# A change to a kernel

A Trainium2 kernel in raw Bass. Each change is traced through the code before it is run; then its result is given, and at the end why.

## The inputs

From the reference program:

~~~python
kernel_name = 'mk_perceiver_d2_seqx_r2_9aad09'
~~~

The reference program's inputs, by name, type and shape:

~~~text
x: float32 [16, 64, 512]
ctx_512: float32 [16, 1601, 256]
L0_xattn_Wq: float32 [512, 512]
L0_xattn_bq: float32 [512]
L0_xattn_Wk: float32 [256, 512]
L0_xattn_bk: float32 [512]
L0_xattn_Wv: float32 [256, 512]
L0_xattn_bv: float32 [512]
L0_xattn_Wo: float32 [512, 512]
L0_xattn_bo: float32 [512]
L0_attn_W_logA: float32 [16, 1, 32]
L0_attn_b_logA: float32 [16, 1]
L0_attn_W_XBC: float32 [16, 160, 32]
L0_attn_b_XBC: float32 [16, 160]
L0_attn_W_gate: float32 [16, 32, 32]
L0_attn_b_gate: float32 [16, 32]
L0_attn_W_out: float32 [512, 512]
L0_attn_b_out: float32 [512]
L0_ffn_router_w: float32 [16, 512]
L0_ffn_router_b: float32 [16]
L0_ffn_w1: float32 [2048, 512]
L0_ffn_b1: float32 [2048]
L0_ffn_w2: float32 [512, 2048]
L0_ffn_b2: float32 [512]
L1_xattn_Wq: float32 [512, 512]
L1_xattn_bq: float32 [512]
L1_xattn_Wk: float32 [256, 512]
L1_xattn_bk: float32 [512]
L1_xattn_Wv: float32 [256, 512]
L1_xattn_bv: float32 [512]
L1_attn_Wq: float32 [512, 64]
L1_attn_Wk: float32 [512, 64]
L1_attn_Wv: float32 [512, 512]
L1_ffn_w_gate: float32 [1536, 512]
L1_ffn_w_up: float32 [1536, 512]
L1_ffn_w_down: float32 [512, 1536]
~~~

## The kernel

This version passes the check below. Parts that the changes do not touch are left out, as marked.

~~~python
from contextlib import ExitStack
import numpy as np
import concourse.bass as bass
from concourse import mybir
F32 = mybir.dt.float32
BF16 = mybir.dt.bfloat16
I16 = mybir.dt.int16
U16 = mybir.dt.uint16
ALU = mybir.AluOpType
ACT = mybir.ActivationFunctionType
AX = mybir.AxisListType.X
P = 128
B, L, D = 16, 64, 512
TOK = B * L
NT = TOK // P
# ... lines 16 to 24 left out
QW = 401
# ... lines 26 to 30 left out
ROWS = P // NROW
WKW = (2 * NROW - 1) * ROWS
def turned(c):
    return c * NROW // 4
EPS = 1e-5
ROUND = 12582912.0
BARRED = 1e38
FAR = -3.0e38
QMAX = 32767.0
class Kit:
# ... lines 41 to 47 stand in the diff
        self.w2 = nc.dram_tensor("ffn_w2_parts", (P, 2, NB, D), BF16, kind="Internal").ap()
        self.queries = nc.dram_tensor("q_rows", (B, P // 4, 4 * 2 * KD * L), BF16, kind="Internal").ap()
        self.scratch = {n: nc.dram_tensor(f"parts_{n}", (P, 2, WCOLS), BF16, kind="Internal").ap()
                        for n in Dequant.MATRICES}
    def sb(self, ctx, name, shape, dt=F32):
        return ctx.enter_context(self.nc.sbuf_tensor(name, shape, dt))
    def ps(self, ctx, name, shape, dt=F32):
        return ctx.enter_context(self.nc.psum_tensor(name, shape, dt))
# ... lines 56 to 68 stand in the diff
            pe.matmul(bank[:, 0:2 * P], pattern[:, 0:P], pattern, start=True, stop=True)
    def clear_semaphores(self):
# ... lines 71 to 73 left out
class Norm:
    def __init__(self, k, ctx, name, x, ident, banks, xT, loaded=None, xhat=None, split=None, home=None):
# ... lines 76 to 86 stand in the diff
            self.rstd = home[:, 8 * NT:9 * NT].rearrange("p (t n) -> p t n", t=NT)
            self.small = home[:, 9 * NT:13 * NT].rearrange("p (a t) -> p a t", a=4)
        self.xhat = k.sb(ctx, name + "_xhat", [P, NT, D]) if xhat is None else xhat
        self.s_stats = k.sem(ctx, name + "_stats_done")
        self.s_var = k.sem(ctx, name + "_var_done")
        self.s_root = k.sem(ctx, name + "_root_done")
        self.s_hat = k.sem(ctx, name + "_xhat_done")
# ... lines 94 to 109 stand in the diff
        ve, root, r, u = (self.small[:, n, :] for n in range(4))
        dve.tensor_scalar(ve, self.meanvar[:, :, 1], EPS, None, ALU.add).then_inc(self.s_var, 1)
        dve.wait_ge(self.s_root, 1)
        dve.reciprocal(r, root).then_inc(self.s_var, 1)
        dve.wait_ge(self.s_var, 2)
        dve.tensor_tensor(u, r, r, ALU.mult).then_inc(self.s_var, 1)
        dve.wait_ge(self.s_var, 3)
        dve.tensor_tensor(u, u, ve, ALU.mult).then_inc(self.s_var, 1)
        dve.wait_ge(self.s_var, 4)
        dve.tensor_scalar(u, u, -0.5, 1.5, ALU.mult, ALU.add).then_inc(self.s_var, 1)
        dve.wait_ge(self.s_var, 5)
        dve.tensor_tensor(self.rstd[:, :, 0], r, u, ALU.mult).then_inc(self.s_var, 1)
        dve.wait_ge(self.s_var, 6)
    def hat_on_vector(self, dve, tiles):
        for t in tiles:
            dve.tensor_scalar(self.xhat[:, t, :], self.x[:, t, :], self.meanvar[:, t, 0:1],
                              self.rstd[:, t, :], ALU.subtract, ALU.mult).then_inc(self.s_hat, 1)
# ... lines 127 to 129 left out
    def turn_on_tensor(self, pe, t, ready=None):
# ... lines 131 to 133 left out
        for j in range(KD):
            last = pe.transpose(self.banks[t % len(self.banks)][:, j * P:(j + 1) * P],
                                self.xhat[:, t, j * P:(j + 1) * P], self.ident[:])
        last.then_inc(self.s_turned, 1)
    def on_scalar(self, nc, act):
        self.root_on_scalar(nc, act)
# ... lines 140 to 145 stand in the diff
        act.wait_ge(self.s_turned, t + 1)
        for dst in (self.xT,) if self.split is None else (self.xT, self.split[0]):
# ... lines 148 to 156 left out
class SharedNorm(Norm):
    HALF = NT // 2
    BY_SCALAR = (2, 4, 6)
# ... lines 160 to 167 stand in the diff
        eng.wait_ge(self.s_xT, sum(t < tiles for t in self.BY_SCALAR))
        eng.wait_ge(self.s_xT_dve, sum(t < tiles for t in self.BY_VECTOR))
    def turn_on_tensor(self, pe, t):
# ... lines 171 to 176 left out
        for j in range(KD):
            last = pe.transpose(self.banks[t % len(self.banks)][:, j * P:(j + 1) * P],
# ... lines 179 to 187 stand in the diff
            act.wait_ge(self.s_turned, t + 1)
# ... lines 189 to 198 stand in the diff
                            self.banks[t % len(self.banks)][:].rearrange("p (j n) -> p j n", j=KD)).then_inc(self.s_xT_dve, 1)
PROJ = []
# ... lines 201 to 205 left out
NPROJ = len(PROJ)
# ... lines 207 to 216 left out
def batch_plan(b):
    slots = []
    for p in range(NPAIR if b < B else 4):
        steps = [("proj", n) for n in range(*SLICES[p])] if b < B - 1 else []
        if b == B - 1:
            steps.append(("tile", p - 1) if p else ("bias", 0))
        if 2 <= NPAIR * b + p < NPAIR * B + 2:
# ... lines 224 to 226 left out
        if b == B and p == 3:
# ... lines 228 to 230 left out
PLANS = [batch_plan(b) for b in range(B + 1)]
RING_BASE = [NPROJ]
for _plan in PLANS:
    RING_BASE.append(RING_BASE[-1] + sum(1 for s in _plan for e in s if e[0] != "pv"))
def ring_events(b, p):
    g = RING_BASE[b] + sum(1 for s in PLANS[b][:p] for e in s if e[0] != "pv")
    groups = 0
    for e in PLANS[b][p]:
        if e[0] == "pv":
            yield e, None, False
        else:
            yield e, g, groups == EXP_AFTER and b < B
# ... lines 243 to 246 left out
def cross0_batches(k, ident, tri, low, qT, wk, wv, bk, catT, bvT, wo):
    nc, d = k.nc, k.d
    with ExitStack() as ctx:
# ... lines 250 to 261 left out
        last = kT[:, 0].rearrange("p s m n -> p (s m n)").bitcast(F32)
# ... lines 263 to 270 left out
        home_x = k.x
# ... lines 272 to 286 left out
        scores = score[:].rearrange("p (c n) -> p c n", c=4)[:, :, 0:QW]
        ring = [k.ps(ctx, f"x0_ring{n}", [P, 512]) for n in range(RING)]
        pv = k.ps(ctx, "x0_pv", [P, 512])
        s_x = [k.sem(ctx, f"q0_x_in{n}") for n in range(2)]
# ... lines 291 to 303 left out
        norm = Norm(k, ctx, "q0", x, ident, quarter[0:2], xT, lambda t: (s_x[t // 4], 16), xhat=x, home=norm_home)
# ... lines 305 to 310 stand in the diff
        set_ph = k.sem(ctx, "x0_prob_pad_set")
# ... lines 312 to 315 left out
        ring_free = k.sem(ctx, "x0_ring_free")
# ... lines 317 to 331 left out
        x_done = k.sem(ctx, "o0_x_done")
        block = ctx.enter_context(nc.Block())
        ctxT = d["ctxT"].rearrange("b (j p) n -> p b j n", p=P)
        PAIRS = NPAIR * B
        LAST = PAIRS - NPAIR
        OUTS = [next(g for e, g, _ in ring_events(b + 1, 2) if e[0] == "out") for b in range(B)]
        OUT = OUTS[B - 2]
        BIAS = next(g for e, g, _ in ring_events(B - 1, 0) if e[0] == "bias")
# ... lines 340 to 342 left out
        def _(sp):
            def load_chunk(b, c, ready):
                if b >= B:
# ... lines 346 to 350 left out
            def load_queries(b, free):
                if b >= B:
# ... lines 353 to 359 left out
            for n in range(2):
                sp.dma_start(x[:, 4 * n:4 * n + 4, :], xv[:, 4 * n:4 * n + 4, :]).then_inc(s_x[n], 16)
# ... lines 362 to 426 left out
        def _(pool):
# ... lines 428 to 496 left out
        def _(pe):
# ... lines 498 to 622 left out
        def _(act):
            def project_hi(n, par, g):
                kind, c, m = PROJ[n]
                act.wait_ge(ring_full, g + 1)
                if kind == "K":
                    n0, w = QW * c, QUARTERS[c][1]
                    nc.scalar.activation(kT[:, par, 0, m, n0:n0 + w], ring[g % RING][:, 0:w], ACT.Identity,
                                         bias=bk[:, KD * turned(c) + m:KD * turned(c) + m + 1]).then_inc(hi_done, 1)
# ... lines 631 to 634 left out
            def exps(g):
# ... lines 636 to 638 left out
                nc.scalar.activation(prob[:, g % 2, :].rearrange("p (c n) -> p c n", n=QW), scores, ACT.Exp,
                                     bias=nmax[:, g % 2:g % 2 + 1],
# ... lines 641 to 652 left out
            for b, plan in enumerate(PLANS):
                for p in range(len(plan)):
# ... lines 655 to 657 left out
                    for e, g, vector in ring_events(b, p):
# ... lines 659 to 668 left out
                        if e[0] == "out":
                            act.wait_ge(hi_done, g)
                            act.wait_ge(ring_full, g + 1)
                            nc.scalar.copy(shares_of[e[1] == B - 1], ring[g % RING][:, 4 * L:8 * L]).then_inc(hi_done, 1)
                            continue
                        if vector or e[0] in ("tile", "bias"):
# ... lines 675 to 680 left out
        def _(dve):
# ... lines 682 to 685 left out
            def project_hi(n, par, g):
                kind, c, m = PROJ[n]
                dve.wait_ge(ring_full, g + 1)
                if kind == "K":
                    n0, w = QW * c, QUARTERS[c][1]
                    dve.tensor_scalar(kT[:, par, 0, m, n0:n0 + w], ring[g % RING][:, 0:w],
                                      bk[:, KD * turned(c) + m:KD * turned(c) + m + 1], None, ALU.add).then_inc(hi_done, 1)
# ... lines 693 to 696 left out
            def project_lo(n, par, g):
                kind, c, m = PROJ[n]
                dve.wait_ge(hi_done, g + 1)
                if kind == "K":
                    n0, w = QW * c, QUARTERS[c][1]
                    dve.scalar_tensor_tensor(
                        kT[:, par, 1, m, n0:n0 + w], ring[g % RING][:, 0:w],
                        bk[:, KD * turned(c) + m:KD * turned(c) + m + 1],
                        kT[:, par, 0, m, n0:n0 + w], ALU.add, ALU.subtract).then_inc(ring_free, 1)
                else:
                    kw = PTILES[m][1]
                    dve.tensor_tensor(v[0:kw, par, m, :, 1, :],
                                      ring[g % RING][0:kw, :].rearrange("p (h d) -> p h d", h=H),
                                      v[0:kw, par, m, :, 0, :], ALU.subtract).then_inc(ring_free, 1)
# ... lines 711 to 713 left out
            def residual(t):
                dve.wait_ge(x_in[t >= X_EARLY], 16 * (X_EARLY if t < X_EARLY else NT - X_EARLY))
                if t < NT - 1:
                    dve.wait_ge(ring_free, next(g for e, g, _ in ring_events(B - 1, t + 1) if e[0] == "tile") + 1)
# ... lines 718 to 724 stand in the diff
                dve.wait_ge(pv_done, g + 1)
                dve.tensor_reduce(sums_of[g >= LAST][:, g % NPAIR, :], pv[:, 0:2 * L].rearrange("p (s q) -> p q s", s=2), AX,
                                  ALU.add).then_inc(sum_done, 1)
# ... lines 728 to 737 left out
            dve.tensor_tensor(fold[:], half[:, :, 0, :], half[:, :, 1, :], ALU.add).then_inc(fold_set, 1)
# ... lines 739 to 746 left out
            for n, (m, c) in enumerate(qgroups):
                dve.wait_ge(s_q, n + 1)
                dve.tensor_scalar(qf[:, n % 2, :], quarter[2 + n % 2], bq[:, m:m + 1], float(DH) ** -0.5,
                                  ALU.add, ALU.mult).then_inc(s_qf, 1)
# ... lines 751 to 763 left out
            for b, plan in enumerate(PLANS):
                for p in range(len(plan)):
                    pair = NPAIR * b + p
                    if b < B:
                        dve.wait_ge(s_done, pair + 1)
                        dve.tensor_reduce(nmax[:, pair % 2:pair % 2 + 1], scores, mybir.AxisListType.XY, ALU.max,
# ... lines 770 to 772 left out
                    if b == B and p == 0:
                        low_of_last()
                    if b == B and p < 3:
                        for t in ((0, 1, 2), (3,), (4,))[p]:
                            residual(t)
                    for e, g, vector in ring_events(b, p):
# ... lines 779 to 782 left out
                        elif e[0] == "out":
                            dve.wait_ge(hi_done, g + 1)
                            dve.tensor_tensor(catT[:, :, L * e[1]:L * e[1] + L],
                                              ring[g % RING][:, 0:4 * L].rearrange("p (n q) -> p n q", n=4),
                                              shares_of[e[1] == B - 1].rearrange("p (n q) -> p n q", n=4), ALU.mult).then_inc(ring_free, 1)
                        elif e[0] in ("tile", "bias"):
                            t = e[1]
                            if e[0] == "bias":
# ... lines 791 to 796 stand in the diff
                                to, to_add = bo, bo
                            for n, done in ((0, hi_done), (D // 2, ring_free)):
                                w = slice(n, n + D // 2)
                                dve.tensor_tensor(to[:, w], ring[g % RING][:, w], to_add[:, w], ALU.add).then_inc(done, 1)
                    if b < B:
                        inverse(pair)
# ... lines 803 to 809 stand in the diff
XA = P + 4
SETS = (6, 0, 2)
def state_space(k, ident, tri, x):
    nc, d = k.nc, k.d
    with ExitStack() as ctx:
# ... lines 815 to 860 left out
        s_x = k.sem(ctx, "m_x_full")
# ... lines 862 to 874 left out
        s_yg = k.sem(ctx, "m_yg_done")
# ... lines 876 to 881 stand in the diff
        steps = [(w, g, c) for w in range(2) for g in range(KD) for c in range(2)]
# ... lines 883 to 888 left out
        def _(pool):
# ... lines 890 to 893 left out
            for i in range(16):
# ... lines 895 to 898 left out
                pool.tensor_tensor(fw_parts[:, u, 0], fw[:, u], zero[:].broadcast_to([P, 1024]), ALU.add).then_inc(s_fhi, 1)
# ... lines 900 to 902 left out
        def _(sp):
# ... lines 904 to 930 left out
            for i in range(16):
                for h, done in ((0, s_fhi), (1, s_flo)):
                    sp.wait_ge(done, i + 1)
# ... lines 934 to 944 left out
        def _(pe):
# ... lines 946 to 1036 left out
        def _(act):
# ... lines 1038 to 1060 left out
        def _(dve):
            norm.on_vector(dve)
            dve.wait_ge(s_w, 16 * 6)
            for t in range(NT):
                dve.wait_ge(s_x, t + 1)
                if t >= 2:
                    dve.wait_ge(s_xn, t - 1)
                dve.tensor_tensor(xb[:, t % 2, :].rearrange("p (b g n) -> p b g n", b=2, g=2), projected(t)[:, :, :, 0:P],
                                  bX[:].rearrange("p (b g n) -> p b g n", b=2, g=2), ALU.add).then_inc(s_xb, 1)
                dve.tensor_tensor(la[:, t, :].rearrange("p (b g n) -> p b g n", b=2, g=2), projected(t)[:, :, :, P:XA],
                                  bA[:].rearrange("p (b g n) -> p b g n", b=2, g=2), ALU.add).then_inc(s_la, 1)
# ... lines 1072 to 1076 left out
            dve.tensor_scalar(barred[:], tri[:].unsqueeze(1).broadcast_to([P, 4, P]), -BARRED, BARRED,
                              ALU.mult, ALU.add).then_inc(s_bar, 1)
            dve.wait_ge(s_c, 1)
            for n in range(2):
# ... lines 1081 to 1091 left out
                dve.tensor_scalar(minus3[part_rows, c], cum3[part_rows, c], -1.0, None, ALU.mult).then_inc(s_cumT, 1)
            dve.wait_ge(s_b, 16 * 5)
            for n in range(2 * KD):
                dve.wait_ge(s_g, n + 1)
                dve.tensor_scalar(gT[:, n // 2, 512 * (n % 2):512 * (n % 2) + 512], banks[4 + n % 2],
                                  bG[:, n // 2:n // 2 + 1], None, ALU.add).then_inc(s_gT, 1)
            def gated(n):
                t, g = units[n]
                dve.wait_ge(s_y, n + 1)
                dve.tensor_tensor(yg[:, g, t * P:(t + 1) * P], banks[6 + n % 2][:, 0:P],
                                  gT[:, g, t * P:(t + 1) * P], ALU.mult).then_inc(s_yg, 1)
            def mixed(n):
# ... lines 1104 to 1107 left out
                for r in range(2):
                    last = dve.tensor_tensor(mix[:, n % 2, r::2, :], dec[:, n % 2, r::2, :],
                                             banks[2 + 2 * (n % 2) + r][:, 0:2 * P].rearrange("p (a i) -> p a i", a=2),
                                             ALU.mult)
                last.then_inc(s_mix, 1)
            for n, (t, g) in enumerate(units):
# ... lines 1114 to 1116 left out
                if 4 <= n < 4 + NT:
                    dve.tensor_tensor(x[:, n - 4, :], x[:, n - 4, :], bO[:], ALU.add).then_inc(s_xo, 1)
# ... lines 1119 to 1128 stand in the diff
TOPK = NB // 4
MASKED = 3
def block_ffn(k, ident, x, wqk, bqk):
    nc, d = k.nc, k.d
    with ExitStack() as ctx:
        h = k.sb(ctx, "f_h", [P, 2, NB, TOK], BF16)
        early = h[:, 0].rearrange("p a n -> p (a n)").bitcast(F32)
        xhat = early[:, 0:NT * D].rearrange("p (t n) -> p t n", t=NT)
# ... lines 1137 to 1175 left out
        s_hhi = k.sem(ctx, "f_h_hi_done")
        s_hlo = k.sem(ctx, "f_h_lo_done")
# ... lines 1178 to 1183 stand in the diff
        norm = Norm(k, ctx, "f", x, ident, banks[0:2], xT, xhat=xhat, split=(xs[:, 0], xs[:, 1]))
        block = ctx.enter_context(nc.Block())
# ... lines 1186 to 1192 left out
        def _(sp):
# ... lines 1194 to 1210 left out
        def _(pool):
            pool.memset(lower[:], 1.0).then_inc(s_set, 1)
            pool.wait_ge(s_set, 1)
            pool.affine_select(out=lower[:], in_=lower[:], compare_op=ALU.is_ge, fill=0.0, base=-1,
# ... lines 1215 to 1222 left out
        def _(pe):
# ... lines 1224 to 1306 left out
        def _(act):
# ... lines 1308 to 1316 left out
            for n, (blk, c) in enumerate(groups):
# ... lines 1318 to 1320 left out
                nc.scalar.activation(masked[:, n % MASKED, :], hidden_banks[n % 6][:], ACT.Relu,
                                     bias=b1[:, blk:blk + 1]).then_inc(s_masked, 1)
# ... lines 1323 to 1336 left out
        def _(dve):
# ... lines 1338 to 1346 left out
            def softmax(c):
# ... lines 1348 to 1360 left out
                dve.tensor_tensor(p, p, wide(s[:, 2]), ALU.mult).then_inc(s_v[c], 1)
# ... lines 1362 to 1366 left out
            def below(c):
                dve.wait_ge(s_v[c], 7)
                dve.tensor_tensor(beats[:, 1], beats[:, 0], lower[:].unsqueeze(1).broadcast_to([P, 4, NB, NB]),
                                  ALU.mult).then_inc(s_v[c], 1)
            def beaten(c):
                dve.wait_ge(s_v[c], 8)
                dve.tensor_reduce(rank[:, 0, tiles(c), :], beats[:, 1], AX, ALU.add).then_inc(s_v[c], 1)
            def beating(c):
                dve.wait_ge(s_v[c], 8)
                dve.tensor_reduce(rank[:, 1, tiles(c), :], beats[:, 1].rearrange("p t i j -> p t j i"), AX,
                                  ALU.add).then_inc(s_v[c], 1)
            def masked_of(c):
# ... lines 1379 to 1383 left out
                dve.scalar_tensor_tensor(mask[:, tiles(c), :], rank[:, 2, tiles(c), :], float(NB - 1 - TOPK),
                                         order[:].broadcast_to([P, 4, NB]), ALU.add, ALU.is_lt).then_inc(s_v[c], 1)
            def turned_mask(c):
                dve.wait_ge(s_mtt, c + 1)
                dve.tensor_scalar(maskT[:, 512 * c:512 * c + 512], banks[c][0:NB, :], -1.0, OFF,
                                  ALU.add, ALU.mult).then_inc(s_mtc, 1)
# ... lines 1390 to 1402 left out
            for n in range(len(groups)):
                if n == SECOND:
                    turned_mask(1)
                if n >= NB and n - NB < NT:
                    dve.tensor_tensor(x[:, n - NB, :], x[:, n - NB, :], b2[:], ALU.add).then_inc(s_xo, 1)
# ... lines 1408 to 1412 left out
            for t in range(NT):
                for slot in range(len(groups) + 3 * t, len(groups) + 3 * t + 3):
                    for i in dq.fronts(slot):
# ... lines 1416 to 1424 stand in the diff
        qk = k.sb(ctx, "y_qk", [P, NT, KC, P])
# ... lines 1426 to 1432 left out
def cross1_queries(k, ident, x, wqk, bqk, qk, cq, cT, cT_in, cn, cn_in):
    nc, d = k.nc, k.d
    with ExitStack() as ctx:
# ... lines 1436 to 1446 left out
        s_x = k.sem(ctx, "yq_x_done")
        norm = SharedNorm(k, ctx, "yq", x, ident, banks[0:2] + banks[4:8], xT)
# ... lines 1449 to 1451 left out
        def _(sp):
# ... lines 1453 to 1461 left out
        def _(pe):
# ... lines 1463 to 1481 left out
        def _(act):
            norm.on_scalar(nc, act)
        @block.vector
        def _(dve):
            def keyed_out(n):
                m, c = kgroups[n]
                dve.wait_ge(s_k, n + 1)
                dve.tensor_scalar(qk[:, 4 * c:4 * c + 4, m, :], keyed[n][:].rearrange("p (t q) -> p t q", q=P),
                                  bqk[:, m:m + 1], None, ALU.add).then_inc(s_qk, 1)
# ... lines 1491 to 1493 left out
            def value_bias(t):
                dve.tensor_tensor(x[:, t, :], x[:, t, :], bv[:], ALU.add).then_inc(s_x, 1)
# ... lines 1496 to 1508 left out
            dve.tensor_scalar(cq[:], banks[6][:, 0:NT], bqk[:, KC:KC + 1], None, ALU.add).then_inc(s_x, 1)
def cross1_batches(k, ident, x, qk, cq, cT, cT_in, cn, cn_in):
    nc, d = k.nc, k.d
    with ExitStack() as ctx:
# ... lines 1513 to 1531 left out
        s_pv = k.sem(ctx, "y_pv_full")
# ... lines 1533 to 1538 stand in the diff
        ctxN = d["ctx"].rearrange("b p n -> p b n")
        @block.sync
        def _(sp):
            def load(u, par, ready):
                sp.wait_ge(s_s, ready)
                sp.dma_start(qs[:, par], qk[:, bass.ds(u, 1)].rearrange("p a j q -> p (a j) q")).then_inc(qs_in[par], 16)
                for s in range(2):
                    src = ctxT[:, bass.ds(2 * u + s, 1)].rearrange("p a j n -> p (a j) n")
                    sp.dma_start(cT[:, par, s], src).then_inc(cT_in[par], 16)
                sp.wait_ge(s_pv, ready)
                for s in range(2):
                    src = ctxN[:, bass.ds(2 * u + s, 1)].rearrange("p a n -> p (a n)")
# ... lines 1551 to 1564 left out
        def _(pe):
            def tile(u, par, scores, products):
                if scores:
# ... lines 1568 to 1582 left out
                if products:
# ... lines 1584 to 1619 left out
                    if not (isinstance(u, int) and u == 1):
                        pe.wait_ge(s_x, u - 1)
# ... lines 1622 to 1626 left out
        def _(act):
            def tile(u, par, scores, products):
# ... lines 1629 to 1637 left out
                if scores:
                    act.wait_ge(s_m, 3 * u + 3)
                    nc.scalar.activation(prob[:, par, :], score[:, 0:NK], ACT.Exp, bias=stat[:, par, 2:3],
# ... lines 1641 to 1648 left out
        def _(dve):
            def tile(u, par, scores, products):
                if scores:
                    dve.wait_ge(s_s, u + 1)
                    dve.tensor_reduce(stat[:, par, 0:1], score[:, 0:NK], AX, ALU.max).then_inc(s_m, 1)
                    dve.wait_ge(s_m, 3 * u + 1)
                    share = cq[:, u:u + 1] if isinstance(u, int) else cq[:, bass.ds(u, 1)]
# ... lines 1656 to 1661 stand in the diff
                    dve.reciprocal(rinv[:], stat[:, other, 3:4]).then_inc(s_inv, 1)
                    dve.wait_ge(s_inv, u)
                    dve.wait_ge(s_pv, u)
                    dve.tensor_scalar(o[:], pv[:, 0:CD], rinv[:], None, ALU.mult).then_inc(s_o, 1)
                    dve.wait_ge(s_wo, u)
                    if isinstance(u, int):
                        xt = x[:, u - 1, :]
# ... lines 1669 to 1675 stand in the diff
    nc, d = k.nc, k.d
    with ExitStack() as ctx:
# ... lines 1678 to 1696 left out
        s_e = k.sem(ctx, "s_exp_done")
        s_t = k.sem(ctx, "s_turned")
# ... lines 1699 to 1704 stand in the diff
        block = ctx.enter_context(nc.Block())
        @block.sync
        def _(sp):
# ... lines 1708 to 1715 left out
        def _(pe):
# ... lines 1717 to 1729 left out
            def scores(c):
# ... lines 1731 to 1741 left out
            def outputs(t):
                pe.wait_ge(s_vc, t + 1)
                pe.wait_ge(s_tc, t // HALF + 1)
                if t >= 2:
                    pe.wait_ge(s_x, t - 1)
# ... lines 1747 to 1776 left out
        def _(act):
# ... lines 1778 to 1780 left out
            def exps(c):
                act.wait_ge(s_b, c + 1)
                for t in range(HALF * c, HALF * c + HALF):
                    nc.scalar.activation(prob[:, t, :], sc[:, t, :], ACT.Exp, bias=stat[:, 1, t:t + 1],
# ... lines 1785 to 1793 left out
        def _(dve):
# ... lines 1795 to 1799 left out
            for c in range(2):
                part = slice(HALF * c, HALF * c + HALF)
                dve.wait_ge(s_s, c + 1)
                dve.tensor_tensor(sc[:, part, :], banks[4 + c][:].rearrange("p (t n) -> p t n", t=HALF),
                                  low[:].unsqueeze(1).broadcast_to([P, HALF, P]), ALU.add).then_inc(s_sc, 1)
# ... lines 1805 to 1807 left out
                dve.tensor_scalar(stat[:, 1, part], stat[:, 0, part], -float(DQ) ** -0.5, None, ALU.mult).then_inc(s_b, 1)
# ... lines 1809 to 1811 left out
                                banks[6 + c][:].rearrange("p (t q) -> p t q", q=P)).then_inc(s_tc, 1)
            dve.wait_ge(s_e, NT)
# ... lines 1814 to 1823 stand in the diff
WCOLS = NF * D // P
class Dequant:
# ... lines 1826 to 1829 left out
    def __init__(self, k, ctx, stage):
# ... lines 1831 to 1843 left out
        self.s_out = [k.sem(ctx, f"w_out{n}") for n in range(self.PARTS)]
# ... lines 1845 to 1862 left out
    def on_sync(self, sp, between, other_loads):
# ... lines 1864 to 1868 left out
        def turn(i):
            u = i % self.PARTS
            if i >= self.PARTS:
                sp.wait_ge(self.s_out[u], 16 * (i // self.PARTS))
            for h, done in ((0, self.s_hi), (1, self.s_lo)):
                sp.wait_ge(done, i + 1)
# ... lines 1875 to 1891 left out
        for n in range(self.PARTS):
            sp.wait_ge(self.s_out[n], 16 * (self.count // self.PARTS))
    def front_on_vector(self, dve, i):
# ... lines 1895 to 1900 left out
        dve.tensor_scalar(s, s, 1.0 / 7.0, 1e-12, ALU.mult, ALU.max).then_inc(self.s_unit, 1)
# ... lines 1902 to 1904 left out
        dve.tensor_tensor(blocks, blocks, inv.unsqueeze(2).broadcast_to([P, 512 // QB, QB]),
                          ALU.mult).then_inc(self.s_unit, 1)
        dve.wait_ge(self.s_unit, 5 * i + 4)
        dve.tensor_scalar(w, w, ROUND, ROUND + 7.0, ALU.add, ALU.min).then_inc(self.s_unit, 1)
        dve.wait_ge(self.s_unit, 5 * i + 5)
        dve.scalar_tensor_tensor(blocks, blocks, ROUND, s.unsqueeze(2).broadcast_to([P, 512 // QB, QB]),
                                 ALU.subtract, ALU.mult).then_inc(self.s_back, 1)
# ... lines 1912 to 1920 left out
def quant_ffn(k, ident, x, wug, wd, s_w):
    nc, d = k.nc, k.d
    with ExitStack() as ctx:
# ... lines 1924 to 1926 left out
        xhat = early[:, 0:NT * D].rearrange("p (t n) -> p t n", t=NT)
# ... lines 1928 to 1935 left out
        amax = k.sb(ctx, "g_amax", [P, 5, 2 * MF])
# ... lines 1937 to 1946 stand in the diff
        s_all = k.sem(ctx, "g_peak_all")
# ... lines 1948 to 1966 left out
        s_x = k.sem(ctx, "g_x_done")
        s_st = k.sem(ctx, "g_stored")
        norm = Norm(k, ctx, "g", x, ident, banks, None, xhat=xhat)
# ... lines 1970 to 1978 left out
        def _(sp):
            out = k.out.rearrange("(t p) n -> p t n", p=P)
            for t in range(NT):
                sp.wait_ge(s_x, t + 1)
# ... lines 1983 to 1985 left out
        def _(pool):
            pool.memset(big[:], ROUND).then_inc(s_big, 1)
            pool.wait_ge(s_peak, 1)
            pool.partition_all_reduce(peak[:, 0, 1:2], peak[:, 0, 0:1], P, bass.bass_isa.ReduceOp.max).then_inc(s_all, 1)
        @block.tensor
        def _(pe):
# ... lines 1992 to 2022 left out
            for n, (m, at) in enumerate(HALVES):
                pe.wait_ge(s_ol, n + 1)
                for t in range(at.start // P, at.stop // P):
# ... lines 2026 to 2028 left out
                    if m == MF - 1:
# ... lines 2030 to 2040 stand in the diff
            for t in range(NT):
                act.wait_ge(norm.s_turned, t + 1)
                nc.scalar.activation(uT[:, :, t * P:(t + 1) * P], banks[t][:].rearrange("p (j n) -> p j n", j=KD),
                                     ACT.Identity, bias=big[:], scale=unit[:, 0, 1:2]).then_inc(norm.s_xT, 1)
# ... lines 2045 to 2049 left out
            def rounded(dst, src, n, done):
                nc.scalar.activation(dst, src, ACT.Identity, bias=big[:], scale=unit[:, n, 1:2]).then_inc(done, 1)
# ... lines 2052 to 2085 left out
        def _(dve):
# ... lines 2087 to 2091 left out
                dve.wait_ge(s_all, n + 1)
            def unit_of(n, count):
# ... lines 2094 to 2103 stand in the diff
                part = slice(NT // 2 * n, NT // 2 * n + NT // 2)
                dve.tensor_reduce(amax[:, 0, part], xhat[:, part, :], AX, ALU.max,
# ... lines 2106 to 2129 left out
            def chain(c):
                if 2 <= c <= MF + 1:
                    i = c - 2
                    dve.wait_ge(s_sg, i + 1)
                    dve.tensor_scalar(tmp[:, i % NB_T, :], tmp[:, i % NB_T, :], 65535.0 / 65536.0, ROUND / 65536.0,
                                      ALU.min, ALU.add).then_inc(s_s2, 1)
                    dve.wait_ge(s_s2, i + 1)
                    dve.tensor_tensor(gate[:, i, :], fraction[:, i % NB_T, :], whole[1][:, i, :],
                                      ALU.mult).then_inc(s_gs, 1)
# ... lines 2139 to 2155 left out
            dve.tensor_scalar(unit[:, 2, 2:3], peak[:, 2, 1:2], unit[:, 1, 0:1], 2.0 ** -16 / QMAX,
                              ALU.mult, ALU.mult).then_inc(s_unit, 1)
# ... lines 2158 to 2162 left out
            dve.tensor_scalar(unit[:, 2, 1:2], unit[:, 2, 3:4], unit[:, 1, 0:1], 2.0 ** -16,
                              ALU.mult, ALU.mult).then_inc(s_unit, 1)
# ... lines 2165 to 2167 left out
            dve.tensor_tensor(unit[:, 3, 2:3], unit[:, 2, 0:1], unit[:, 3, 0:1], ALU.mult).then_inc(s_unit, 1)
            dve.wait_ge(s_unit, 11)
            dve.tensor_scalar(unit[:, 3, 3:4], unit[:, 3, 2:3], 1.0 / QMAX, None, ALU.mult).then_inc(s_unit, 1)
# ... lines 2171 to 2173 left out
            for m in range(MF):
                dve.wait_ge(s_h1, m + 1)
                dve.wait_ge(s_u1, m + 1)
                dve.tensor_tensor(gate[:, m, :], whole[1][:, m, :], whole[0][:, m, :], ALU.mult).then_inc(s_h2, 1)
# ... lines 2178 to 2183 left out
            dve.tensor_scalar(unit[:, 4, 0:1], peak[:, 4, 1:2], unit[:, 3, 3:4], 1e-12, ALU.mult,
# ... lines 2185 to 2188 left out
            dve.tensor_tensor(unit[:, 4, 1:2], unit[:, 4, 2:3], unit[:, 3, 2:3], ALU.mult).then_inc(s_unit, 1)
# ... lines 2190 to 2195 left out
            for t in range(NT):
                dve.wait_ge(s_y, t + 1)
                dve.scalar_tensor_tensor(x[:, t, :], banks[t][:], unit[:, 4, 0:1], x[:, t, :], ALU.mult,
                                         ALU.add).then_inc(s_x, 1)
def cross0(k, ident, tri, low, x):
    d = k.d
    with ExitStack() as c0:
        catT = k.sb(c0, "catT", [P, 4, TOK])
        bvT = k.sb(c0, "bvT", [P, 4])
        qT = x[:].rearrange("p t n -> p (t n)").bitcast(BF16).rearrange("p (b h m q) -> p b h m q", b=B, h=2, m=KD)
# ... lines 2206 to 2210 left out
def build(nc, d, out):
    k = Kit(nc, d, out)
    with ExitStack() as ctx:
        ident = k.sb(ctx, "ident", [P, P])
        tri = k.sb(ctx, "tri", [P, P])
        low = k.sb(ctx, "low", [P, P])
# ... lines 2217 to 2222 stand in the diff
            wqk = k.sb(both, "wqk", [P, KD, CD + 1])
# ... lines 2224 to 2232 left out
def load_small(k, pairs):
    nc = k.nc
    with ExitStack() as ctx:
# ... lines 2236 to 2238 left out
        def _(sp):
# ... lines 2240 to 2259 left out
    ctx = i["ctx_512"]
# ... lines 2261 to 2304 left out
~~~

## The check

Each version is built for the chip and then run in the instruction-level simulator with its race detector on. The run must end, and the outputs must be finite and agree with the reference within bounds. A version can fail by a data race, a semaphore race, a deadlock, NaN or inf, wrong values, a read of memory that it has not written, or a refusal by the build. The simulator fills memory that was never written with NaN and refuses most reads of bytes that still belong to an earlier tile.

## Change 1, to the kernel above

~~~diff
--- before.py
+++ after.py
@@ -41,7 +41,7 @@
     def __init__(self, nc, d, out):
         self.nc, self.d, self.out = nc, d, out
         self.used = []
-        self.stats = None
+        self.stats = self.meanvar = self.rstd = self.shift = None
         self.x = None
         self.picks = nc.dram_tensor("head_picks", (P, H * P), BF16, kind="Internal").ap()
         self.w1 = nc.dram_tensor("ffn_w1_parts", (4, P, 2, KD, 512), BF16, kind="Internal").ap()
@@ -56,13 +56,32 @@
     def sem(self, ctx, name):
         self.used.append(self.nc.alloc_semaphore(name=name))
         return self.used[-1]
-    def tile_stats(self, dve, x, t, done):
+    def tile_stats(self, dve, x, t, done, counted):
         dve.wait_ge(*done)
         if isinstance(t, int):
-            dve.bn_stats(self.stats[:, t, :], x[:, t, :])
+            dve.bn_stats(self.stats[:, t, :], x[:, t, :]).then_inc(counted, 1)
         else:
             dve.bn_stats(self.stats[:, bass.ds(t, 1), :].rearrange("p a n -> p (a n)"),
-                         x[:, bass.ds(t, 1), :].rearrange("p a n -> p (a n)"))
+                         x[:, bass.ds(t, 1), :].rearrange("p a n -> p (a n)")).then_inc(counted, 1)
+    def norm_scales(self, dve, first, last, step, base):
+        var, r, u = self.meanvar[:, first:last, 1], self.rstd[:, first:last, 0], self.shift[:, first:last]
+        if base:
+            dve.wait_ge(step, base)
+        for t in range(first, last):
+            dve.bn_aggr(self.meanvar[:, t, :], self.stats[:, t, :]).then_inc(step, 1)
+        full = base + last - first
+        dve.wait_ge(step, full)
+        dve.tensor_scalar(r, var, EPS, -0.5, ALU.add, ALU.mult).then_inc(step, 1)
+        dve.wait_ge(step, full + 1)
+        dve.tensor_tensor(u, r, r, ALU.mult).then_inc(step, 1)
+        dve.wait_ge(step, full + 2)
+        dve.scalar_tensor_tensor(u, var, EPS, u, ALU.add, ALU.mult).then_inc(step, 1)
+        dve.wait_ge(step, full + 3)
+        dve.tensor_scalar(u, u, -0.5, 1.5, ALU.mult, ALU.add).then_inc(step, 1)
+        dve.wait_ge(step, full + 4)
+        dve.tensor_tensor(r, r, u, ALU.mult).then_inc(step, 1)
+        dve.wait_ge(step, full + 5)
+        dve.scalar_tensor_tensor(u, self.meanvar[:, first:last, 0], -1.0, r, ALU.mult, ALU.mult).then_inc(step, 1)
     def keep_busy(self, pe, ident, bank, count):
         pattern = ident[:].bitcast(BF16)
         for _ in range(count):
@@ -76,11 +95,9 @@
         self.split = split
         self.x, self.ident, self.banks, self.xT = x, ident, banks, xT
         self.loaded = loaded
+        self.k = k
         if home is None:
-            self.stats = k.sb(ctx, name + "_stats", [P, NT, 6]) if loaded else k.stats
-            self.meanvar = k.sb(ctx, name + "_meanvar", [P, NT, 2])
-            self.rstd = k.sb(ctx, name + "_rstd", [P, NT, 1])
-            self.small = k.sb(ctx, name + "_small", [P, 4, NT])
+            self.meanvar, self.rstd = k.meanvar, k.rstd
         else:
             self.stats = home[:, 0:6 * NT].rearrange("p (t n) -> p t n", t=NT)
             self.meanvar = home[:, 6 * NT:8 * NT].rearrange("p (t n) -> p t n", t=NT)
@@ -94,16 +111,24 @@
         self.s_low = k.sem(ctx, name + "_low_done")
         self.s_turned = k.sem(ctx, name + "_turned")
         self.s_xT = k.sem(ctx, name + "_xT_done")
+    LAST_SCALES = 7
     def on_vector(self, dve):
-        self.small_on_vector(dve)
-        self.hat_on_vector(dve, range(NT))
+        if self.loaded:
+            self.small_on_vector(dve)
+            self.hat_on_vector(dve, range(NT))
+        else:
+            self.hat_on_vector(dve, range(NT // 2))
+            self.last_scales_on_vector(dve)
+            self.hat_on_vector(dve, range(NT // 2, NT))
+    def last_scales_on_vector(self, dve):
+        self.k.norm_scales(dve, NT - 1, NT, self.s_var, 0)
+        dve.wait_ge(self.s_var, self.LAST_SCALES)
     def small_on_vector(self, dve):
-        before = NT if self.loaded else 0
-        if self.loaded:
-            for t in range(NT):
-                dve.wait_ge(*self.loaded(t))
-                dve.bn_stats(self.stats[:, t, :], self.x[:, t, :]).then_inc(self.s_stats, 1)
-            dve.wait_ge(self.s_stats, before)
+        before = NT
+        for t in range(NT):
+            dve.wait_ge(*self.loaded(t))
+            dve.bn_stats(self.stats[:, t, :], self.x[:, t, :]).then_inc(self.s_stats, 1)
+        dve.wait_ge(self.s_stats, before)
         for t in range(NT):
             dve.bn_aggr(self.meanvar[:, t, :], self.stats[:, t, :]).then_inc(self.s_stats, 1)
         dve.wait_ge(self.s_stats, before + NT)
@@ -140,6 +165,8 @@
         for t in range(NT):
             self.turned_on_scalar(nc, act, t)
     def root_on_scalar(self, nc, act):
+        if not self.loaded:
+            return
         act.wait_ge(self.s_var, 1)
         nc.scalar.activation(self.small[:, 1, :], self.small[:, 0, :], ACT.Sqrt).then_inc(self.s_root, 1)
     def turned_on_scalar(self, nc, act, t):
@@ -160,8 +187,7 @@
     BY_VECTOR = (0, 1, 3, 5, 7)
     def __init__(self, k, ctx, name, x, ident, banks, xT):
         super().__init__(k, ctx, name, x, ident, banks, xT)
-        self.shift = k.sb(ctx, name + "_shift", [P, NT])
-        self.s_shift = k.sem(ctx, name + "_shift_done")
+        self.shift = k.shift
         self.s_hat_act = k.sem(ctx, name + "_xhat_scalar_done")
         self.s_xT_dve = k.sem(ctx, name + "_xT_vector_done")
     def wait_turned(self, eng, tiles):
@@ -179,9 +205,9 @@
                                 self.xhat[:, t, j * P:(j + 1) * P], self.ident[:])
         last.then_inc(self.s_turned, 1)
     def on_scalar(self, nc, act):
-        self.root_on_scalar(nc, act)
-        act.wait_ge(self.s_shift, 1)
         for t in range(self.HALF, NT):
+            if t == NT - 1:
+                act.wait_ge(self.s_var, self.LAST_SCALES)
             nc.scalar.activation(self.xhat[:, t, :], self.x[:, t, :], ACT.Identity, bias=self.shift[:, t:t + 1],
                                  scale=self.rstd[:, t, :]).then_inc(self.s_hat_act, 1)
         for t in self.BY_SCALAR:
@@ -189,10 +215,8 @@
             nc.scalar.copy(self.xT[:, :, t * P:(t + 1) * P],
                            self.banks[t % len(self.banks)][:].rearrange("p (j n) -> p j n", j=KD)).then_inc(self.s_xT, 1)
     def on_vector(self, dve):
-        self.small_on_vector(dve)
-        dve.scalar_tensor_tensor(self.shift[:], self.meanvar[:, :, 0], -1.0, self.rstd[:, :, 0], ALU.mult,
-                                 ALU.mult).then_inc(self.s_shift, 1)
         self.hat_on_vector(dve, range(self.HALF))
+        self.last_scales_on_vector(dve)
         for t in self.BY_VECTOR:
             dve.wait_ge(self.s_turned, t + 1)
             dve.tensor_copy(self.xT[:, :, t * P:(t + 1) * P],
@@ -305,6 +329,7 @@
         qgroups = [(m, c) for m in range(KD) for c in range(TOK // 512)]
         ctx_in = [k.sem(ctx, f"x0_ctx_in{n}") for n in range(2)]
         spilled = k.sem(ctx, "x0_q_spilled")
+        stats_done = k.sem(ctx, "x0_tiles_counted")
         qp_in = [k.sem(ctx, f"x0_qp_in{n}") for n in range(2)]
         set_done = k.sem(ctx, "x0_set")
         set_pad = k.sem(ctx, "x0_pad_set")
@@ -718,7 +743,7 @@
                 dve.tensor_tensor(home_x[:, t, :], home_x[:, t, :], kept[t] if t < NT - 1 else bo,
                                   ALU.add).then_inc(x_done, 1)
                 if t < NT - 1:
-                    k.tile_stats(dve, home_x, t, (x_done, t + 1))
+                    k.tile_stats(dve, home_x, t, (x_done, t + 1), stats_done)
                 else:
                     dve.wait_ge(x_done, NT)
             def summed(g):
@@ -791,6 +816,8 @@
                                 dve.wait_ge(bo_in, 16)
                             elif t == 0:
                                 dve.wait_ge(ring_free, BIAS + 1)
+                            elif t == NT - 1:
+                                k.norm_scales(dve, 0, NT - 1, stats_done, NT - 1)
                             dve.wait_ge(ring_full, g + 1)
                             to, to_add = (kept[t], bo) if t < NT - 1 else (home_x[:, t, :], home_x[:, t, :])
                             if e[0] == "bias":
@@ -803,7 +830,7 @@
                     if b == B and p == 2:
                         for t in range(5, NT):
                             residual(t)
-            k.tile_stats(dve, home_x, NT - 1, (ring_free, RING_BASE[B + 1]))
+            k.tile_stats(dve, home_x, NT - 1, (ring_free, RING_BASE[B + 1]), stats_done)
 def load_x_again(k, sp, x, s_in):
     sp.dma_start(x[:], k.d["x"].rearrange("(t p) n -> p t n", p=P)).then_inc(s_in, 16)
 NS = 64
@@ -876,6 +903,7 @@
         s_o = k.sem(ctx, "m_o_full")
         s_xo = k.sem(ctx, "m_xo")
         s_out = k.sem(ctx, "m_out")
+        s_stats = k.sem(ctx, "m_tiles_counted")
         norm = Norm(k, ctx, "m", x, ident, banks[0:2], xT)
         yg = norm.xhat[:].rearrange("p t n -> p (t n)").rearrange("p (g n) -> p g n", g=KD)
         block = ctx.enter_context(nc.Block())
@@ -1119,10 +1147,12 @@
             for n in range(len(units) - 3, len(units)):
                 gated(n)
             for t in range(NT):
+                if t == NT - 1:
+                    k.norm_scales(dve, 0, NT - 1, s_stats, NT - 1)
                 dve.wait_ge(s_xo, NT)
                 dve.wait_ge(s_o, t + 1)
                 dve.tensor_tensor(x[:, t, :], x[:, t, :], banks[6 + t % 2][:], ALU.add).then_inc(s_out, 1)
-                k.tile_stats(dve, x, t, (s_out, t + 1))
+                k.tile_stats(dve, x, t, (s_out, t + 1), s_stats)
 TERMS = ((0, 0), (1, 0), (0, 1))
 NB, BW = 16, 128
 OFF = 1e30
@@ -1178,6 +1208,7 @@
         s_y = k.sem(ctx, "f_y_full")
         s_xo = k.sem(ctx, "f_x_bias")
         s_out = k.sem(ctx, "f_out")
+        s_stats = k.sem(ctx, "f_tiles_counted")
         s_late = k.sem(ctx, "f_next_in")
         s_next = k.sem(ctx, "f_next_full")
         s_nextc = k.sem(ctx, "f_next_done")
@@ -1416,9 +1447,11 @@
                         dq.front_on_vector(dve, i)
                     for i in dq.turns(slot):
                         dq.low_on_vector(dve, i)
+                if t == NT - 1:
+                    k.norm_scales(dve, 0, NT - 1, s_stats, NT - 1)
                 dve.wait_ge(s_y, t + 1)
                 dve.tensor_tensor(x[:, t, :], x[:, t, :], out_banks[t][:], ALU.add).then_inc(s_out, 1)
-                k.tile_stats(dve, x, t, (s_out, t + 1))
+                k.tile_stats(dve, x, t, (s_out, t + 1), s_stats)
 def cross1(k, ident, x, wqk, bqk):
     nc, d = k.nc, k.d
     with ExitStack() as ctx:
@@ -1533,6 +1566,7 @@
         s_inv = k.sem(ctx, "y_inv_done")
         s_o = k.sem(ctx, "y_o_done")
         s_wo = k.sem(ctx, "y_wout_full")
+        s_stats = k.sem(ctx, "y_tiles_counted")
         s_x = k.sem(ctx, "y_x_done")
         block = ctx.enter_context(nc.Block())
         ctxT = d["ctxT"].rearrange("b (j p) n -> p b j n", p=P)
@@ -1656,6 +1690,8 @@
                     dve.tensor_tensor(stat[:, par, 1:2], stat[:, par, 0:1], share, ALU.add).then_inc(s_m, 1)
                     dve.wait_ge(s_m, 3 * u + 2)
                     dve.tensor_tensor(stat[:, par, 2:3], share, stat[:, par, 1:2], ALU.subtract).then_inc(s_m, 1)
+                if not scores:
+                    k.norm_scales(dve, 0, NT - 1, s_stats, NT - 1)
                 if products:
                     other = 1 - par
                     dve.wait_ge(s_e, u)
@@ -1669,7 +1705,7 @@
                     else:
                         xt = x[:, bass.ds(u - 1, 1), :].rearrange("p a n -> p (a n)")
                     dve.tensor_tensor(xt, xt, wb[:], ALU.add).then_inc(s_x, 1)
-                    k.tile_stats(dve, x, u - 1, (s_x, u))
+                    k.tile_stats(dve, x, u - 1, (s_x, u), s_stats)
             each_tile(dve, tile)
 DQ = 64
 def self1(k, ident, low, x, wug, wd, w_in):
@@ -1699,6 +1735,7 @@
         s_tc = k.sem(ctx, "s_turned_done")
         s_r = k.sem(ctx, "s_inv_done")
         s_o = k.sem(ctx, "s_o_full")
+        s_stats = k.sem(ctx, "s_tiles_counted")
         s_x = k.sem(ctx, "s_x_done")
         norm = SharedNorm(k, ctx, "sn", x, ident, banks[0:6], xT)
         HALF = NT // 2
@@ -1814,10 +1851,12 @@
             dve.reciprocal(stat[:, 3, :], stat[:, 2, :]).then_inc(s_r, 1)
             dve.wait_ge(s_r, 1)
             for t in range(NT):
+                if t == NT - 1:
+                    k.norm_scales(dve, 0, NT - 1, s_stats, NT - 1)
                 dve.wait_ge(s_o, t + 1)
                 dve.scalar_tensor_tensor(x[:, t, :], banks[2 + t % 2][:], stat[:, 3, t:t + 1], x[:, t, :],
                                          ALU.mult, ALU.add).then_inc(s_x, 1)
-                k.tile_stats(dve, x, t, (s_x, t + 1))
+                k.tile_stats(dve, x, t, (s_x, t + 1), s_stats)
 NF = 1536
 MF = NF // P
 QB = 32
@@ -1937,10 +1976,8 @@
         peak = k.sb(ctx, "g_peak", [P, 5, 2])
         unit = k.sb(ctx, "g_unit", [P, 5, 4])
         big = k.sb(ctx, "g_round", [P, 1])
-        shift = k.sb(ctx, "g_shift", [P, NT])
         banks = [k.ps(ctx, f"g_bank{n}", [P, 512]) for n in range(8)]
         s_big = k.sem(ctx, "g_round_set")
-        s_shift = k.sem(ctx, "g_shift_done")
         s_hat2 = k.sem(ctx, "g_xhat_scalar_done")
         s_spread = k.sem(ctx, "g_peak_spread")
         s_peak = k.sem(ctx, "g_peak")
@@ -2030,11 +2067,10 @@
                         last.then_inc(s_y, 1)
         @block.scalar
         def _(act):
-            act.wait_ge(norm.s_var, 1)
-            nc.scalar.activation(norm.small[:, 1, :], norm.small[:, 0, :], ACT.Sqrt).then_inc(norm.s_root, 1)
-            act.wait_ge(s_shift, 1)
             for t in range(NT // 2, NT):
-                nc.scalar.activation(xhat[:, t, :], x[:, t, :], ACT.Identity, bias=shift[:, t:t + 1],
+                if t == NT - 1:
+                    act.wait_ge(norm.s_var, norm.LAST_SCALES)
+                nc.scalar.activation(xhat[:, t, :], x[:, t, :], ACT.Identity, bias=k.shift[:, t:t + 1],
                                      scale=norm.rstd[:, t, :]).then_inc(s_hat2, 1)
             act.wait_ge(s_big, 1)
             act.wait_ge(s_unit, 2)
@@ -2094,10 +2130,8 @@
                 dve.tensor_scalar(unit[:, n, 0:1], peak[:, n, 1:2], 1.0 / QMAX, 1e-12, ALU.mult, ALU.max).then_inc(s_unit, 1)
                 dve.wait_ge(s_unit, count)
                 dve.reciprocal(unit[:, n, 1:2], unit[:, n, 0:1]).then_inc(s_unit, 1)
-            norm.small_on_vector(dve)
-            dve.scalar_tensor_tensor(shift[:], norm.meanvar[:, :, 0], -1.0, norm.rstd[:, :, 0], ALU.mult,
-                                     ALU.mult).then_inc(s_shift, 1)
             norm.hat_on_vector(dve, range(NT // 2))
+            norm.last_scales_on_vector(dve)
             dve.wait_ge(norm.s_hat, NT // 2)
             for n, done in ((0, norm.s_hat), (1, s_hat2)):
                 dve.wait_ge(done, NT // 2)
@@ -2217,6 +2251,9 @@
         x = k.sb(ctx, "x", [P, NT, D])
         k.x = x
         k.stats = k.sb(ctx, "x_stats", [P, NT, 6])
+        k.meanvar = k.sb(ctx, "x_meanvar", [P, NT, 2])
+        k.rstd = k.sb(ctx, "x_rstd", [P, NT, 1])
+        k.shift = k.sb(ctx, "x_shift", [P, NT])
         cross0(k, ident, tri, low, x)
         state_space(k, ident, tri, x)
         with ExitStack() as both:
~~~

### Trace

1. The hunks in order.
- `Kit.__init__`: placeholders for `meanvar`, `rstd`, `shift`.
- `tile_stats` gains a counter. New `norm_scales` covers `meanvar`, `rstd`, `shift` and `stats` over tiles first..last.
- `Norm.__init__`: without `home`, shared `k.meanvar` and `k.rstd`; no own `stats` or `small`.
- `on_vector`, `last_scales_on_vector`, `small_on_vector`, `root_on_scalar`: unloaded norms lose the Sqrt path.
- `SharedNorm`: shared `shift`; `s_shift` removed; ScalarE waits `s_var` 7 at t = 7.
- cross0, state_space, block_ffn, cross1_batches, self1: a new counter each, and `norm_scales(0, NT - 1, ..., NT - 1)` before the last tile.
- quant_ffn: own `shift`, `s_shift` and the Sqrt removed.
- `build`: three tensors, 64 + 32 + 32 bytes per partition.

2. Counter arithmetic, last tile. `norm_scales(dve, 7, 8, s_var, 0)`: `base` is 0, so no first wait. One `bn_aggr` makes 1, `full` = 1. Then `tensor_scalar` makes 2, `tensor_tensor` 3 (after wait 2), `scalar_tensor_tensor` 4 (after wait 3), `tensor_scalar` 5 (after wait 4), `tensor_tensor` into r 6 (after wait 5), and the shift 7 (after wait 6). `LAST_SCALES = 7` is exactly the total. Both the VectorE wait and the ScalarE wait can be met, and only when everything has landed.

3. Counter arithmetic, seven tiles. NT = 16·64/128 = 8. Tiles 0..6 each add 1 through `tile_stats`, giving 7; `dve.wait_ge(step, 7)` passes. Seven `bn_aggr` give 14 = `full`. The chain waits 14, 15, 16, 17, 18, 19 and ends at 20. The eighth `tile_stats` adds one more, to 21, with no printed wait after it. No foreign increment can meet a wait at 14 to 19, because `tile_stats` for tile 7 is issued after the whole chain. Every same-engine read after write in this chain has a semaphore, one of the cures that the Trainium skill (VectorE: DVE Perf Modes) names, as its DRAIN gives no data visibility.

4. Are there seven statistics before `norm_scales` in each user?
- state_space, block_ffn, self1: at t = 7 the previous trips issued t = 0..6. Yes.
- cross1_batches: products at u record tile u - 1; the call with `not scores` is u = 8, so u = 1..7 recorded 0..6. The call precedes its `products` branch. Yes. `each_tile` itself is left out.
- cross0: `residual(t)` for 0..4 runs at b == B, p = 0..2, and 5..7 at the end of p = 2; 5 and 6 record statistics. The tile 7 event appears to belong to the left-out steps of `if b == B and p == 3`, since b == B - 1 uses `("tile", p - 1)`. The printed residual order supports it: seven counts precede p = 3. Otherwise the wait would be unmet, but no printed line indicates that.

5. Does anything read `stats[:, 7, :]` before it is written? The last `tile_stats` ends the previous stage's VectorE program. `bn_aggr` in the next stage reads it. The stages use separate `nc.Block()` contexts; the old path also crossed there without an in-kernel semaphore. The exit code of the block is not printed; the only new items to cross it are rstd, meanvar and shift for tiles 0..6, all issued before that same last `tile_stats`. The shift write precedes tile 7's wait and statistics in program order on the same engine, so for VectorE's own reads the crossing is no weaker than that of the statistics.

6. Could ScalarE read `shift` or `rstd` while VectorE rewrites them? In self1, ScalarE's hats read columns 4..7. VectorE waits `s_turned` 8 in `BY_VECTOR` before going on; transposes of tiles 4..7 consume those hats. The rewrite at t = 7 comes long after. Last-scales writes column 7 while ScalarE may read columns 4, 5, 6: disjoint bytes. ScalarE reaches column 7 only after `act.wait_ge(self.s_var, self.LAST_SCALES)`. In cross1 the queries and batches are different blocks. quant_ffn never rewrites columns 0..6. Closed.

7. Removed waits and names. `small_on_vector` still runs for the loaded norm "q0", which has `home`, so `self.small` exists there. The unloaded ones no longer run `small_on_vector`, so no wait on `s_root` remains for them, and `root_on_scalar` returns early where it is called. `norm.small` and `s_shift` are gone together from quant_ffn with both their waits and increments. `self.k` is set before use. `build` assigns the tensors before cross0. All Norms printed without `home` are also without `loaded`, so the missing `self.stats` is not touched.

8. Operands. All are fp32 SBUF at full partitions with matching shapes: `var` is [P, 7] with step 2, `r` [P, 7], `u` [P, 7]. In-place u and r use equal patterns, elementwise. Growth in cross0 is 128 bytes per partition; the total cannot be formed from the printed lines, so a refusal for space remains a small residue.

9. Now the arithmetic of the chain. What should r hold? The removed unloaded path computed ve = var + EPS, root = sqrt(ve), r = 1/root, then one Newton step r·(1.5 - 0.5·r²·ve). The new first line is `dve.tensor_scalar(r, var, EPS, -0.5, ALU.add, ALU.mult)`. By its two operations this is r = (var + EPS)·(-0.5), a product, not the power -0.5. No other line forms a reciprocal root: `reciprocal` and Sqrt are both absent from this path.

10. Can the Newton step rescue it? With ve = 1: r = -0.5; u = 0.25; u = 0.25·1 = 0.25; u = -0.125 + 1.5 = 1.375; r = -0.6875. The true value is 1. With ve = 2: r = -1, u = 1, u = 2, u = 0.5, r = -0.5 against 0.707. In general r = -0.75·ve + 0.0625·ve⁴. Sign and size are both wrong, so xhat is negated and misscaled. For large ve the quartic term grows quickly: ve = 3 gives about 2.8, ve = 10 gives about 617.

11. Reach of the fault. Norms m, f, yq, sn and g all take `rstd` from this chain, for every tile, tile 7 included. `shift` = -mean·r is consistent with r, so it does not mask the error. Five residual stages are fed wrong normalised rows: the gated state space, the top-k routing, attention and the quantised FFN. Agreement within bounds is not credible.

12. Finite or not? xhat is finite for moderate variance. Softmaxes subtract their maximum. The quantiser floors its unit at 1e-12. If the residual variance climbs above about 3, the quartic growth over several norms could exceed fp32 range and give inf. Weight scales are not printed. With variance near 1 to 2 the multiplier stays below 1 in magnitude, which favours finite wrong numbers.

13. Weighing. Synchronisation and counts close; the 128 bytes in cross0 and overflow by quartic growth are possible but uncertain. The product in place of the reciprocal root is certain on every schedule. The forecast is finite outputs that disagree with the reference, with NaN or inf as the runner-up.

Verdict before the run: it gives wrong values (chance of passing: 3 in 100).

### Result

The version produced NaN or inf.

~~~text
NonfiniteError: x_shift has 338 nonfinite elements, 37.723214285714285%
~~~

## Trying a fix

Step 9 found the product in place of the power -0.5; steps 10 and 12 give its growth. The message's 338 elements at 37.7232 percent make 896 = 128·7, the `x_shift` columns 0..6 of the seven-tile call. The repair raises `var + EPS` to -0.5.

~~~diff
--- before.py
+++ after.py
@@ -72,5 +72,5 @@
         full = base + last - first
         dve.wait_ge(step, full)
-        dve.tensor_scalar(r, var, EPS, -0.5, ALU.add, ALU.mult).then_inc(step, 1)
+        dve.tensor_scalar(r, var, EPS, -0.5, ALU.add, ALU.pow).then_inc(step, 1)
         dve.wait_ge(step, full + 1)
         dve.tensor_tensor(u, r, r, ALU.mult).then_inc(step, 1)
~~~

With a power as second operation, `r` starts at the reciprocal root and the Newton step refines it, so the quartic growth ends for both calls of `norm_scales`. Instruction count, increments and space stay unchanged. The risks are the power operation itself, which no printed line uses, and a second fault in a left-out line that the wrong scale hid. Steps 2, 3 and 6 hold, which makes a pass likely. Chance of passing: 93 in 100.

The patched version was refused by the build.

~~~text
DOES NOT COMPILE: (TensorScalarPtr: I-16470)Source Kernel "kernel:"File "kernel.py",line 74 [INTERNAL_ERROR] [NCC_IXCG864] ISA check failed
 6# 0x00005606DF72959B in bin/walrus_driver
[cut]
~~~

### A second try, on top of the first

The run shows that the first cause stands untested and its patch fell short. The message names TensorScalarPtr at line 74 with "ISA check failed"; its stack is cut. Counted from the diff's line 56, line 74 is the patched `tensor_scalar`. It differs from the line that did build only in its second operation, so the power is what the build refuses there. A repair can supply the reciprocal root from operations the kernel already builds. For `s = (1 + ve) / 2`, the average of `s` and `ve / s` tends to the root of `ve`, for every positive `ve`. Twelve rounds in `r` and `u`, then `reciprocal`, give the seed of the Newton step. Mending `norm_scales` serves all callers. Fifty more increments move `LAST_SCALES` from 7 to 57.

~~~diff
--- before.py
+++ after.py
@@ -72,5 +72,20 @@
         full = base + last - first
         dve.wait_ge(step, full)
-        dve.tensor_scalar(r, var, EPS, -0.5, ALU.add, ALU.pow).then_inc(step, 1)
+        dve.tensor_scalar(r, var, EPS + 1.0, 0.5, ALU.add, ALU.mult).then_inc(step, 1)
+        for _ in range(12):
+            dve.wait_ge(step, full + 1)
+            dve.reciprocal(u, r).then_inc(step, 1)
+            dve.wait_ge(step, full + 2)
+            dve.scalar_tensor_tensor(u, var, EPS, u, ALU.add, ALU.mult).then_inc(step, 1)
+            dve.wait_ge(step, full + 3)
+            dve.tensor_tensor(r, r, u, ALU.add).then_inc(step, 1)
+            dve.wait_ge(step, full + 4)
+            dve.tensor_scalar(r, r, 0.5, None, ALU.mult).then_inc(step, 1)
+            full += 4
+        dve.wait_ge(step, full + 1)
+        dve.reciprocal(u, r).then_inc(step, 1)
+        dve.wait_ge(step, full + 2)
+        dve.tensor_scalar(r, u, 1.0, None, ALU.mult).then_inc(step, 1)
+        full += 2
         dve.wait_ge(step, full + 1)
         dve.tensor_tensor(u, r, r, ALU.mult).then_inc(step, 1)
@@ -112,5 +127,5 @@
         self.s_turned = k.sem(ctx, name + "_turned")
         self.s_xT = k.sem(ctx, name + "_xT_done")
-    LAST_SCALES = 7
+    LAST_SCALES = 57
     def on_vector(self, dve):
         if self.loaded:
~~~

Every operation used is one the kernel already builds. The count for tile 7 is 1 + 1 + 48 + 2 + 5 = 57, and the seven-tile chain waits only on its own increments. No tensor is added. Twelve rounds converge for `ve` from 1e-5 to about 1e6, so `r` stays finite and positive. The remaining risks are a wait in a left-out line that counts `s_var`, and a fault that the refusal or the wrong scale hid. Chance of passing: 88 in 100.

The patched version passed the check.

The pass confirms that a converged root ends the nonfinite `x_shift`; the patched version was not run on a chip. The patch cures the fault and keeps the Sqrt path out of these norms, at fifty more VectorE steps per call. The run does not print the variances that it met, so it does not test the stated range of `ve`. "the seven-tile chain waits only on its own increments" is false: its waits also count the seven of `tile_stats`. No other place needs mending.

## Why change 1 failed

The deciding rule is in the code: an add and a multiply are no root, and a Newton step needs a seed near it. Before the change, `Sqrt` and `reciprocal` supplied that seed. With the wrong seed, rows of large ve come out with variance about ve·r², roughly ve⁹/256, and the residual can carry that to the next norm. A chip would be harmed too, since VectorE computes the same fp32 operations.

The trace in hindsight. Steps 9 to 11 reached the cause, and their figures recount correctly (ve = 2 gives -0.5, ve = 10 gives about 617). Step 10's "so xhat is negated" is too general: r turns positive above ve of about 2.3, as its own values for 3 and 10 show. Step 12 went wrong: "With variance near 1 to 2 the multiplier stays below 1 in magnitude, which favours finite wrong numbers." The variance range was assumed, with nothing printed to support it, although step 10 had just shown quartic growth.

Step 12 named growth over several norms but did not follow it from stage to stage. Of the five norms, m, f and sn feed values into a residual that a later `norm_scales` measures (yq feeds only queries, and g comes last), and `u` holds 0.25·ve³ along the way. One row beyond about 3 can start the escape. That does not prove inf without input and weight scales, but it leaves no ground for ranking finite above inf. Step 12's remarks on softmax and the quantiser did not settle it, because `norm_scales` has no clamp against large values.

The counts in steps 2 and 3 (7, 20, 21) hold for the failing version; the patched version moves them to 57, 70 and 71. The runs showed no second fault in the change: the refusal came from the first try's power operation.

To carry over. When a change replaces a square root and reciprocal by ALU steps, evaluate the seed as written at two or three values. If it is wrong, carry its growth power through every later norm and intermediate before choosing between finite and inf.
